# A change to a kernel

A Trainium2 kernel in raw Bass. Each change is traced through the code before it is run; then its result is given, and at the end why.

## The inputs

From the reference program:

~~~python
kernel_name = 'mk_seq_postln_d1_jaxref_r4_5cb9ad'
_drawn_inputs = setup_inputs
def setup_inputs(seed: int=0):
    np.random.seed(seed)
    _w = jnp.asarray
    def _L0_attn_setup():
        import jax, jax.numpy as jnp
        import numpy as np
        B, S, E, H = (2, 512, 256, 16)
        D = E // H
        key = jax.random.key(seed)
        ks = jax.random.split(key, 8)
        hidden_states = jax.random.normal(ks[0], (B, S, E), dtype=jnp.float32)
        Wq = jax.random.normal(ks[1], (E, E), dtype=jnp.float32) * 0.02
        Wk = jax.random.normal(ks[2], (E, E), dtype=jnp.float32) * 0.02
        Wv = jax.random.normal(ks[3], (E, E), dtype=jnp.float32) * 0.02
        bq = jnp.zeros((E,), jnp.float32)
        bk = jnp.zeros((E,), jnp.float32)
        bv = jnp.zeros((E,), jnp.float32)
        eye = jnp.eye(E, dtype=jnp.float32)
        Wfq = eye + jax.random.normal(ks[4], (E, E), dtype=jnp.float32) * 0.02
        Wfk = eye + jax.random.normal(ks[5], (E, E), dtype=jnp.float32) * 0.02
        bfq = jnp.zeros((E,), jnp.float32)
        bfk = jnp.zeros((E,), jnp.float32)
        return dict(hidden_states=hidden_states, Wq=Wq, bq=bq, Wk=Wk, bk=bk, Wv=Wv, bv=bv, Wfq=Wfq, bfq=bfq, Wfk=Wfk, bfk=bfk)
    _L0_attn_in = _L0_attn_setup()
    def _L0_ffn_setup():
        import jax, jax.numpy as jnp
        import numpy as np
        B, S, D, T = (4, 1024, 256, 8)
        key = jax.random.key(seed)
        k1, k2, k3, k4 = jax.random.split(key, 4)
        x = jax.random.normal(k1, (B, S, D), dtype=jnp.float32)
        tile_sigs = jax.random.normal(k2, (T, D), dtype=jnp.float32)
        bound = 1.0 / np.sqrt(D)
        W = jax.random.uniform(k3, (T, D, D), minval=-bound, maxval=bound, dtype=jnp.float32)
        b = jax.random.uniform(k4, (T, D), minval=-bound, maxval=bound, dtype=jnp.float32)
        return {'x': x, 'tile_sigs': tile_sigs, 'W': W, 'b': b}
    _L0_ffn_in = _L0_ffn_setup()
    _d = {'L0_attn_hidden_states': _L0_attn_in['hidden_states'], 'L0_attn_Wq': _L0_attn_in['Wq'], 'L0_attn_bq': _L0_attn_in['bq'], 'L0_attn_Wk': _L0_attn_in['Wk'], 'L0_attn_bk': _L0_attn_in['bk'], 'L0_attn_Wv': _L0_attn_in['Wv'], 'L0_attn_bv': _L0_attn_in['bv'], 'L0_attn_Wfq': _L0_attn_in['Wfq'], 'L0_attn_bfq': _L0_attn_in['bfq'], 'L0_attn_Wfk': _L0_attn_in['Wfk'], 'L0_attn_bfk': _L0_attn_in['bfk'], 'L0_ffn_tile_sigs': _L0_ffn_in['tile_sigs'], 'L0_ffn_W': _L0_ffn_in['W'], 'L0_ffn_b': _L0_ffn_in['b']}
    _x0 = _d['L0_attn_hidden_states']
    _d['L0_attn_hidden_states'] = jax.random.normal(jax.random.fold_in(jax.random.key(seed), 1), (4, 1024, 256), dtype=_x0.dtype)
    del _x0
    return _d
def setup_inputs(seed=0):
    import zlib
    import numpy as np
    out = dict(_drawn_inputs(seed))
    spreads = {'L0_attn_bq': (0.0, 0.8),
     'L0_attn_bk': (0.0, 0.723),
     'L0_attn_bv': (0.0, 0.1),
     'L0_attn_bfq': (0.0, 0.414),
     'L0_attn_bfk': (0.0, 0.8)}
    factors = {'L0_attn_Wq': 3.13, 'L0_attn_Wfq': 3.15}
    for name, (base, spread) in spreads.items():
        noise = np.random.default_rng([zlib.crc32(name.encode()), seed]).standard_normal(out[name].shape)
        drawn = base * np.exp(spread * noise) if base else spread * noise
        out[name] = jnp.asarray(drawn.astype(out[name].dtype))
    for name, factor in factors.items():
        out[name] = (out[name] * factor).astype(out[name].dtype)
    return out
~~~

## The kernel

This version passes the check below. Parts that the changes do not touch are left out, as marked.

~~~python
from contextlib import ExitStack
import concourse.bass as bass
from concourse import mybir
F32 = mybir.dt.float32
F32R = mybir.dt.float32r
F16 = mybir.dt.float16
I32 = mybir.dt.int32
ALU = mybir.AluOpType
ACT = mybir.ActivationFunctionType
AX = mybir.AxisListType.X
P = 128
HEADS = 16
EPS = 1e-5
BATCH = 8
CHUNK = 4
NT = 32
def front_slot(t):
    return 2 * t
def pair_slot(p):
    return 4 * p + 20
def ctx_slot(t):
    return pair_slot(t // 2) + (1 if t % 2 == 0 else 3)
def kv_slot(b):
    return front_slot(BATCH * b + BATCH - 1) + 5
def g_slot(t):
    b = t // BATCH
    return max(front_slot(t) + 3, kv_slot(b - 1) + 2 if b else 0)
GROUP_SIZES = [8, 4, 4, 4, 4, 4, 4]
GROUP_FIRST = [sum(GROUP_SIZES[:g]) for g in range(len(GROUP_SIZES))]
GROUP_MOST = max(GROUP_SIZES)
def group_slot(g):
    return pair_slot((GROUP_FIRST[g] + GROUP_SIZES[g]) // 2 - 1)
CUTS = [16, 24, 28, 32]
ROW_TILES = [8, 8, 4, 19]
PHASE_FIRST = [sum(ROW_TILES[:k]) for k in range(len(CUTS))]
WORD = 8
WORD_FIRST = [sum(-(-c // WORD) for c in ROW_TILES[:k]) for k in range(len(CUTS) + 1)]
EXPERT_TILES = 39
GROUP = 4
CUT_GROUP = [max(g for g in range(len(GROUP_SIZES)) if GROUP_FIRST[g] < c) for c in CUTS]
EARLY_SLOT = 72
PACED = 12
SLOTS = 150
def c_slot(n):
    return EARLY_SLOT + 2 * n if n < PACED else EARLY_SLOT + 2 * PACED + n - PACED
def group_of(n):
    return range(n - n % GROUP, min(n - n % GROUP + GROUP, EXPERT_TILES))
def ends_group(n):
    return n == group_of(n)[-1]
def group_cols(n):
    return slice(group_of(n)[0], group_of(n)[-1] + 1)
NORM_SLOTS = []
# ... lines 53 to 55 left out
def norm_slot(n):
    return NORM_SLOTS[n]
def at(slot_of, count, lag=0):
    out = {}
    for i in range(count):
        out.setdefault(slot_of(i) + lag, []).append(i)
    return out
def build(nc, x, xT, Wq, Wk, WfqT, WfkT, WvT, bq, bk, bv, bfq, bfk, sigsT, W, b, out):
    N, E = x.shape
    X = W.shape[0]
    BATCHES = 4
# ... lines 67 to 70 left out
    HW = E // HEADS
    HH = HEADS // 2
    KVW = P + HH
    ROW = E + 8
    REGION = N + P
    FILL = X * REGION
    WORDS = WORD_FIRST[-1]
    MOST = 24
    PAIRS = NT // 2
    XT_RING, X_RING, E_RING, ET_RING, Y_RING, XS_RING = 4, 16, 4, 11, 8, 8
    rows = nc.dram_tensor("routed_rows", (FILL + P, ROW), F32, kind="Internal").ap()
    with ExitStack() as ctx:
        def sb(name, shape, dt=F32):
            return ctx.enter_context(nc.sbuf_tensor(name, shape, dt))
        def sem(name):
            return ctx.enter_context(nc.semaphore(name))
        def sems(name, n):
            return [sem(f"{name}{i}") for i in range(n)]
        x_sb = sb("x_sb", [P, X_RING, E])
        xT_sb = sb("xT_sb", [P, 2, 2, CHUNK * P])
        xTs = sb("xTs", [P, XT_RING, 2, 2, P], F32R)
        w_sb = sb("w_sb", [P, 2, X * E])
        bias_sb = sb("bias_sb", [P, X * E])
        wkq = sb("wkq", [P, 2, 2, 2, E], F32R)
        wvT_sb = sb("wvT_sb", [P, 2, E])
        bk_row = sb("bk_row", [P, E])
        bq_row = sb("bq_row", [P, E])
        bv_row = sb("bv_row", [P, E])
        w_raw = sb("w_raw", [P, 4, 2, E])
        b_col = sb("b_col", [P, 2, 2])
        b_wide = sb("b_wide", [P, 2, 2, P])
        bf_row = sb("bf_row", [P, 2, E])
        ident = sb("ident", [P, P])
        head_mask = sb("head_mask", [P, HH])
        before = sb("before", [P, P], F16)
        ones = sb("ones", [P, P], F16)
        one_col = sb("one_col", [P, 1])
        ones_x = sb("ones_x", [P, X])
        eps = sb("eps", [P, 1])
        sigs = sb("sigs", [P, 2, X])
        sign_neg = sb("sign_neg", [P, 2, X])
        sign = sb("sign", [P, 2, X])
        iota_i = sb("iota_i", [P, 2 * X], I32)
        iota_j = sb("iota_j", [P, MOST], I32)
        j_f = sb("j_f", [P, MOST])
        falling = sb("falling", [P, GROUP_MOST, X])
        place_value = sb("place_value", [P, WORD])
        filler = sb("filler", [P, ROW])
        neg_s = sb("neg_s", [P, 3, 2, E])
        neg_max = sb("neg_max", [P, 3, 2])
        ek = sb("ek", [P, 2, E])
        zsum = sb("zsum", [P, 2])
        rz = sb("rz", [P, 2])
        ekn = sb("ekn", [P, E_RING, E])
        esum = sb("esum", [P, 2, E])
        gT_sb = sb("gT_sb", [P, 2, E])
        ksum = sb("ksum", [P, 2])
        kv_tmp = sb("kv_tmp", [P, 2, P])
        kvd = sb("kvd", [P, 2, 2, KVW])
        eq = sb("eq", [P, E_RING, E])
        eT_sb = sb("eT_sb", [P, ET_RING, 2, P])
        rden = sb("rden", [P, 2, 2, 2, HH])
        ctxn = sb("ctxn", [P, 2, 2, E])
        y = sb("y", [P, Y_RING, E])
        stats = sb("stats", [P, NT, 6])
        mv = sb("mv", [P, NT, 2])
        lnv = sb("lnv", [P, NT])
        rstd = sb("rstd", [P, NT])
        nmr = sb("nmr", [P, NT])
        x1 = sb("x1", [P, NT, ROW])
        x1T = sb("x1T", [P, 2, 2, 2, P])
        best = sb("best", [P, GROUP_MOST])
        is_best = sb("is_best", [P, GROUP_MOST, X])
        first = sb("first", [P, GROUP_MOST])
        onehot = sb("onehot", [P, 2, 1 + GROUP_MOST, X], F16)
        at_row = sb("at_row", [P, GROUP_MOST, X])
        row_of = sb("row_of", [P, NT], I32)
        count_i = sb("count_i", [P, X], I32)
        tiles_i = sb("tiles_i", [P, X], I32)
        tiles_f = sb("tiles_f", [P, X])
        taken = sb("taken", [P, X])
        avail = sb("avail", [P, X])
        tile_end = sb("tile_end", [P, X])
        used = sb("used", [P, X])
        base = sb("base", [P, X + 1])
        skip = sb("skip", [P, X])
        past = sb("past", [P, MOST, X])
        skipped = sb("skipped", [P, MOST, X])
        off_f = sb("off_f", [P, MOST])
        exp_f = sb("exp_f", [P, MOST])
        packed = sb("packed", [P, MOST])
        packed_f = sb("packed_f", [P, MOST // WORD])
        row_tab = sb("row_tab", [P, EXPERT_TILES + WORD], I32)
        expert_tab = sb("expert_tab", [P, WORDS], I32)
        pad_tab = sb("pad_tab", [P, X], I32)
        xs = sb("xs", [P, XS_RING, ROW])
        xs_id = sb("xs_id", [P, EXPERT_TILES], I32)
        xsT = sb("xsT", [P, 4, 2, P])
        yc = sb("yc", [P, Y_RING, E])
        c_stats = sb("c_stats", [P, EXPERT_TILES, 6])
        c_mv = sb("c_mv", [P, EXPERT_TILES, 2])
        c_lnv = sb("c_lnv", [P, EXPERT_TILES])
        c_rstd = sb("c_rstd", [P, EXPERT_TILES])
        c_nmr = sb("c_nmr", [P, EXPERT_TILES])
        o_sb = sb("o_sb", [P, Y_RING, E])
        assert X ** WORD <= 1 << 24
        low = [ctx.enter_context(nc.psum_tensor(f"bank{i}", [P, 512], F32)) for i in range(3)]
        pair_banks = ctx.enter_context(nc.psum_tensor("pair_banks", [P, 2, 512], F32))
        high = [ctx.enter_context(nc.psum_tensor(f"bank{i}", [P, 512], F32)) for i in range(5, 8)]
        bank = low + [pair_banks[:, i, :] for i in range(2)] + high
        fold_ps, fold_row_ps = bank[2][:, :], bank[6][:, 0:E]
        proj_ps = [bank[i][:, :].rearrange("p (k e) -> p k e", k=2) for i in range(2)]
        eT_ps = bank[2][:, 0:E].rearrange("p (c t) -> p c t", c=2)
        ctx_pair = pair_banks[:, :, 0:2 * KVW].rearrange("p t (h e) -> p t h e", h=2)
        x1T_ps = bank[5][:, :].rearrange("p (t c n) -> p t c n", t=2, c=2)
        score_ps = bank[6][:, 0:GROUP_MOST * X].rearrange("p (t e) -> p t e", t=GROUP_MOST)
        rank_ps = bank[6][:, GROUP_MOST * X:2 * GROUP_MOST * X].rearrange("p (t e) -> p t e", t=GROUP_MOST)
        count_ps = bank[6][:, 2 * GROUP_MOST * X:2 * GROUP_MOST * X + X]
        gT_ps = bank[7][:, :].rearrange("p (c e) -> p c e", c=2)
        kv_ps = bank[7][:, 0:E].rearrange("p (h e) -> p h e", h=2)
        ksum_ps = bank[7][:, E:E + 2]
        def f_bank(n):
            return n % 2 if n < PHASE_FIRST[-1] else (0, 1, 3)[n % 3]
        def xsT_bank(n):
            return (2, 7)[n % 2] if n < PHASE_FIRST[-1] else (2, 7, 4)[n % 3]
        def last_in_bank(bank_of, n):
            same = [m for m in range(n) if bank_of(m) == bank_of(n)]
            return same[-1] if same else None
        def f_ps(n):
            return bank[f_bank(n)][:, 0:E]
        def xsT_ps(n):
            return bank[xsT_bank(n)][:, 0:E].rearrange("p (c t) -> p c t", c=2)
        wk_loaded, wq_loaded, wv_loaded = sem("wk_loaded"), sem("wq_loaded"), sem("wv_loaded")
        sigs_loaded, wx_loaded, fill_stored = sem("sigs_loaded"), sem("wx_loaded"), sem("fill_stored")
        ones_ready, consts, consts_v = sem("ones_ready"), sem("consts"), sem("consts_v")
        sign_step, sign_ready, prep, w_ready = sem("sign_step"), sem("sign_ready"), sem("prep"), sem("w_ready")
        b_widened, fold_ready, fold_high, fold_saved = sem("b_widened"), sem("fold_ready"), sem("fold_high"), sem("fold_saved")
        xT_loaded, x_loaded = sems("xT_loaded", 2), sems("x_loaded", X_RING // CHUNK)
        xTs_high, xTs_ready = sem("xTs_high"), sem("xTs_ready")
        proj_ready, neg_ready, exp_ready = sem("proj_ready"), sem("neg_ready"), sem("exp_ready")
        rz_ready, ekn_ready, g_done, esum_ready = sem("rz_ready"), sem("ekn_ready"), sem("g_done"), sem("esum_ready")
        gT_saved, kv_ready, ksum_ready = sem("gT_saved"), sem("kv_ready"), sem("ksum_ready")
        kv_biased, kvd_ready = sem("kv_biased"), sem("kvd_ready")
        eT_ready, eT_saved, ctx_ready = sem("eT_ready"), sem("eT_saved"), sem("ctx_ready")
        rden_ready, ctxn_ready, y_ready = sem("rden_ready"), sem("ctxn_ready"), sem("y_ready")
        stats_ready, mv_ready, lnv_ready = sem("stats_ready"), sem("mv_ready"), sem("lnv_ready")
        rstd_ready, nmr_ready, x1_ready = sem("rstd_ready"), sem("nmr_ready"), sem("x1_ready")
        x1T_ready, x1T_saved, scored = sem("x1T_ready"), sem("x1T_saved"), sem("scored")
        best_ready, is_best_ready, ranked_best = sem("best_ready"), sem("is_best_ready"), sem("ranked_best")
        first_ready, onehot_ready, rank_ready = sem("first_ready"), sem("onehot_ready"), sem("rank_ready")
        at_row_ready, row_ready, carry_ready = sem("at_row_ready"), sem("row_ready"), sem("carry_ready")
        rows_stored = sems("rows_stored", len(CUTS))
        count_ready, count_read, table_step = sem("count_ready"), sem("count_read"), sem("table_step")
        row_tab_ready, expert_tab_ready = sem("row_tab_ready"), sem("expert_tab_ready")
        pads_ready, pads_stored = sem("pads_ready"), sem("pads_stored")
        xs_loaded, xs_id_saved = sems("xs_loaded", XS_RING), sem("xs_id_saved")
        xsT_ready, xsT_saved = sem("xsT_ready"), sem("xsT_saved")
        f_ready, f_biased, f_stats, f_mv = sem("f_ready"), sem("f_biased"), sem("f_stats"), sem("f_mv")
        f_lnv, f_rstd, f_nmr, f_normed = sem("f_lnv"), sem("f_rstd"), sem("f_nmr"), sem("f_normed")
        out_stored = sems("out_stored", Y_RING)
        CONSTS = 11 + WORD
        def halves(ap):
            return ap.rearrange("(c p) w -> p c w", c=2)
        def in_all(ap):
            return ap.rearrange("(o w) -> o w", o=1).to_broadcast([P, ap.shape[0]])
        def pair_of(p):
            return slice(2 * p, 2 * p + 2)
        def ring_pair(p, ring):
            return slice(2 * p % ring, 2 * p % ring + 2)
        def esums(t):
            return t // BATCH * (BATCH - 1) + max(t % BATCH, 1)
        def phase_of(cut_list, t):
            return min(k for k, cut in enumerate(cut_list) if t < cut)
        def expert_phase(n):
            return max(k for k, first_n in enumerate(PHASE_FIRST) if first_n <= n)
        def starts_word(n):
            return (n - PHASE_FIRST[expert_phase(n)]) % WORD == 0
        def load_experts(engine, n):
            k = expert_phase(n)
            engine.wait_ge(expert_tab_ready, k + 1)
            w = WORD_FIRST[k] + (n - PHASE_FIRST[k]) // WORD
            return engine.value_load(expert_tab[0:1, w:w + 1], min_val=0, max_val=X ** WORD - 1)
        def expert_columns(word, n):
            bits, i = X.bit_length() - 1, (n - PHASE_FIRST[expert_phase(n)]) % WORD
            return bass.ds(((word >> (bits * i)) & (X - 1)) * E, E)
        def projected(t):
            return t + 2 if t else 1
        splits = at(front_slot, NT, -3)
        fronts, ctxs = at(front_slot, NT), at(ctx_slot, NT)
        pairs = at(pair_slot, PAIRS)
        groups = at(group_slot, len(GROUP_SIZES))
        gs, kvs = at(g_slot, NT), at(kv_slot, BATCHES)
        tiles_c, norms_c = at(c_slot, EXPERT_TILES), at(norm_slot, EXPERT_TILES)
        cut_at = {group_slot(g): k for k, g in enumerate(CUT_GROUP)}
        def scatter_slot(t):
            g = max(g for g in range(len(GROUP_SIZES)) if GROUP_FIRST[g] <= t)
            return group_slot(g) + 15 + t - GROUP_FIRST[g]
        scatters = at(scatter_slot, NT)
        block = ctx.enter_context(nc.Block())
        @block.sync
        def _(sp):
            def load_xT(c):
                if c >= 2:
                    sp.wait_ge(xTs_ready, CHUNK * (c - 1))
                sp.dma_start(xT_sb[:, c % 2, :, :], halves(xT[:, c * CHUNK * P:(c + 1) * CHUNK * P])
                             ).then_inc(xT_loaded[c % 2], 16)
            def load_x(c):
                ring = X_RING // CHUNK
                if c >= ring:
                    sp.wait_ge(y_ready, CHUNK // 2 * (c - ring + 1))
                sp.dma_start(x_sb[:, c % ring * CHUNK:c % ring * CHUNK + CHUNK, :],
                             x[c * CHUNK * P:(c + 1) * CHUNK * P, :].rearrange("(t p) e -> p t e", p=P)
                             ).then_inc(x_loaded[c % ring], 16)
            sp.dma_start(w_raw[:, 0], halves(Wk)).then_inc(wk_loaded, 16)
            sp.dma_start(w_raw[:, 1], halves(WfkT)).then_inc(wk_loaded, 16)
            load_xT(0)
            sp.dma_start(w_raw[:, 2], halves(Wq)).then_inc(wq_loaded, 16)
            sp.dma_start(w_raw[:, 3], halves(WfqT)).then_inc(wq_loaded, 16)
            load_x(0)
            load_xT(1)
            load_x(1)
            sp.dma_start(sigs[:, :, :], halves(sigsT)).then_inc(sigs_loaded, 16)
            sp.dma_start(wvT_sb[:, :, :], halves(WvT)).then_inc(wv_loaded, 16)
            sp.dma_start(bv_row[:, :], in_all(bv)).then_inc(wv_loaded, 16)
            for c in range(2, NT // CHUNK):
                load_xT(c)
                load_x(c)
                if c == 3:
                    for h in range(2):
                        sp.dma_start(w_sb[:, h, :].rearrange("p (x e) -> p x e", x=X),
                                     W[:, h * P:(h + 1) * P, :].rearrange("x p e -> p x e")).then_inc(wx_loaded, 16)
                if c == 4:
                    sp.dma_start(bias_sb[:, :], in_all(b.rearrange("x e -> (x e)"))).then_inc(wx_loaded, 16)
            def first_rows(n, count):
                return nc.values_load_multi_w_load_instructions(
                    row_tab[0:1, n:n + count], engines=[mybir.EngineType.SP], min_val=0, max_val=FILL)[1]
            for k, (first_n, count) in enumerate(zip(PHASE_FIRST, ROW_TILES)):
                last = k == len(CUTS) - 1
                if last:
                    sp.wait_ge(pads_ready, 1)
                    for e in range(X):
                        end = sp.value_load(pad_tab[0:1, e:e + 1], min_val=0, max_val=FILL)
                        sp.dma_start(rows[bass.ds(end, P), :], filler[:, :]).then_inc(pads_stored, 16)
                sp.wait_ge(row_tab_ready, k + 1)
                for n in range(first_n, first_n + count):
                    if n % GROUP == 0:
                        start = first_rows(n, GROUP)
                    if n == first_n:
                        sp.wait_ge(rows_stored[k], 16 * (CUTS[k] - (CUTS[k - 1] if k else 0)))
                        if last:
                            sp.wait_ge(pads_stored, 16 * X)
                            sp.wait_ge(fill_stored, 16)
                    if n >= XS_RING and n % GROUP == 0:
                        sp.wait_ge(xs_id_saved, n // GROUP - XS_RING // GROUP + 1)
                    sp.dma_start(xs[:, n % XS_RING, :], rows[bass.ds(start[n % GROUP], P), :]
                                 ).then_inc(xs_loaded[n % XS_RING], 16)
            for slot in range(Y_RING):
                sp.wait_ge(out_stored[slot], 16 * len(range(slot, EXPERT_TILES, Y_RING)))
        @block.gpsimd
        def _(pool):
            pool.memset(ones[:, :], 1.0).then_inc(ones_ready, 1)
            pool.memset(ident[:, :], 0.0).then_inc(consts, 1)
            pool.memset(head_mask[:, :], 1.0).then_inc(consts, 1)
            pool.memset(before[:, :], 1.0).then_inc(consts, 1)
            pool.memset(eps[:, :], EPS).then_inc(consts, 1)
            pool.memset(one_col[:, :], 1.0).then_inc(consts, 1)
            pool.memset(ones_x[:, :], 1.0).then_inc(consts, 1)
            pool.memset(base[:, X:X + 1], float(FILL // P)).then_inc(consts, 1)
            for i in range(WORD):
                pool.memset(place_value[:, i:i + 1], float(X ** i)).then_inc(consts, 1)
            pool.iota(iota_j[:, :], pattern=[[1, MOST]], base=0, channel_multiplier=0).then_inc(consts, 1)
            pool.iota(iota_i[:, 0:X], pattern=[[-1, X]], base=X, channel_multiplier=0).then_inc(consts, 1)
            pool.iota(iota_i[:, X:2 * X], pattern=[[REGION // P, X]], base=0, channel_multiplier=0).then_inc(consts, 1)
            pool.memset(filler[:, :], 0.0).then_inc(consts, 1)
            pool.wait_ge(consts, CONSTS)
            pool.affine_select(out=ident[:, :], in_=ident[:, :], compare_op=ALU.not_equal, fill=1.0, base=0,
                               pattern=[[-1, P]], channel_multiplier=1).then_inc(consts_v, 1)
            pool.affine_select(out=before[:, :], in_=before[:, :], compare_op=ALU.is_ge, fill=0.0, base=-1,
                               pattern=[[1, P]], channel_multiplier=-1).then_inc(consts_v, 1)
            pool.affine_select(out=head_mask[:, :], in_=head_mask[:, :], compare_op=ALU.is_ge, fill=0.0, base=0,
                               pattern=[[-HW, HH]], channel_multiplier=1).then_inc(consts_v, 1)
            pool.iota(filler[:, E:E + 1].bitcast(I32), pattern=[[0, 1]], base=N,
                      channel_multiplier=0).then_inc(consts_v, 1)
            pool.memset(x1[:, :, E:ROW], 0.0).then_inc(consts_v, 1)
            pool.wait_ge(consts_v, 5)
            pool.affine_select(out=head_mask[:, :], in_=head_mask[:, :], compare_op=ALU.is_ge, fill=0.0,
                               base=HW - 1, pattern=[[HW, HH]], channel_multiplier=-1).then_inc(consts_v, 1)
            pool.iota(x1[:, :, E].bitcast(I32), pattern=[[P, NT]], base=0, channel_multiplier=1).then_inc(consts_v, 1)
            pool.dma_start(rows[FILL:FILL + P, :], filler[:, :]).then_inc(fill_stored, 16)
            last_row, last_token = pool.to_reg(FILL + P - 1), pool.to_reg(N - 1)
            pool.wait_ge(consts_v, 7)
            def expert_weights(c):
                pool.wait_ge(wx_loaded, 48)
                v = w_sb[:, c, :].rearrange("p (x e) -> p x e", x=X)[:, :, c * P:(c + 1) * P]
                pool.tensor_tensor(v, v, ident[:, None, :].to_broadcast([P, X, P]), ALU.add).then_inc(w_ready, 1)
            def sum_keys(t):
                b, k = divmod(t, BATCH)
                if k == 0:
                    return
                if k == 1:
                    if b >= 2:
                        pool.wait_ge(kv_ready, b - 1)
                    first_in = ekn[:, (t - 1) % E_RING, :]
                else:
                    pool.wait_ge(esum_ready, esums(t) - 1)
                    first_in = esum[:, b % 2, :]
                pool.wait_ge(ekn_ready, t + 1)
                pool.tensor_tensor(esum[:, b % 2, :], first_in, ekn[:, t % E_RING, :], ALU.add).then_inc(esum_ready, 1)
            def scatter_x1(t):
                g = max(g for g in range(len(GROUP_SIZES)) if GROUP_FIRST[g] <= t)
                pool.wait_ge(row_ready, g + 1)
                pool.wait_ge(x1_ready, t + 1)
                pool.indirect_dma_start(
                    out=rows, out_offset=bass.IndirectOffsetOnAxis(ap=row_of[:, t:t + 1], axis=0),
                    in_=x1[:, t, :], in_offset=None, bounds_check=last_row,
                    oob_is_err=False).then_inc(rows_stored[phase_of(CUTS, t)], 16)
            def scatter_out(n):
                pool.wait_ge(xs_id_saved, n // GROUP + 1)
                pool.wait_ge(f_normed, n + 1)
                pool.indirect_dma_start(
                    out=out, out_offset=bass.IndirectOffsetOnAxis(ap=xs_id[:, n:n + 1], axis=0),
                    in_=o_sb[:, n % Y_RING, :], in_offset=None, bounds_check=last_token,
                    oob_is_err=False).then_inc(out_stored[n % Y_RING], 16)
            for S in range(SLOTS):
                for t in fronts.get(S - 3, ()):
                    sum_keys(t)
                if S in (36, 38):
                    expert_weights((S - 36) // 2)
                for t in scatters.get(S, ()):
                    scatter_x1(t)
                for n in norms_c.get(S, ()):
                    scatter_out(n)
        @block.scalar
        def _(act):
            act.dma_start(b_col[:, 0], bk).then_inc(wk_loaded, 16)
            act.dma_start(bf_row[:, 0], in_all(bfk)).then_inc(wk_loaded, 16)
            act.dma_start(b_col[:, 1], bq).then_inc(wq_loaded, 16)
            act.dma_start(bf_row[:, 1], in_all(bfq)).then_inc(wq_loaded, 16)
            act.preload_act_table_set("natural_log_exp_and_others")
            def save_eT(t):
                act.wait_ge(eT_ready, t + 1)
                if t >= ET_RING:
                    act.wait_ge(ctx_ready, t - ET_RING + 1)
                act.copy(eT_sb[:, t % ET_RING], eT_ps).then_inc(eT_saved, 1)
            def scale_keys(t):
                act.wait_ge(rz_ready, t + 1)
                if t >= E_RING:
                    act.wait_ge(g_done, t - E_RING + 1)
                    act.wait_ge(esum_ready, esums(t - E_RING))
                act.activation(ekn[:, t % E_RING, :], ek[:, t % 2, :], ACT.Copy,
                               scale=rz[:, t % 2:t % 2 + 1]).then_inc(ekn_ready, 1)
            def deviations(p):
                act.wait_ge(mv_ready, p + 1)
                act.activation(lnv[:, pair_of(p)], mv[:, pair_of(p), 1], ACT.Ln, bias=eps[:, 0:1]).then_inc(lnv_ready, 1)
                act.wait_ge(lnv_ready, p + 1)
                act.activation(rstd[:, pair_of(p)], lnv[:, pair_of(p)], ACT.Exp, scale=-0.5).then_inc(rstd_ready, 1)
            def save_x1T(p):
                act.wait_ge(x1T_ready, p + 1)
                if p >= 2:
                    act.wait_ge(scored, p - 1)
                act.copy(x1T[:, p % 2], x1T_ps).then_inc(x1T_saved, 1)
            def save_gT(b):
                act.wait_ge(g_done, BATCH * (b + 1))
                if b:
                    act.wait_ge(kv_ready, b)
                act.copy(gT_sb[:, :, :], gT_ps).then_inc(gT_saved, 1)
            def normalise(t):
                act.wait_ge(nmr_ready, t // 2 + 1)
                act.activation(x1[:, t, 0:E], y[:, t % Y_RING, :], ACT.Identity, scale=rstd[:, t:t + 1],
                               bias=nmr[:, t:t + 1]).then_inc(x1_ready, 1)
            def key_exponents(t):
                act.wait_ge(neg_ready, 2 * t + 1)
                act.activation(ek[:, t % 2, :], neg_s[:, t % 3, 0, :], ACT.Exp, scale=-1.0,
                               bias=neg_max[:, t % 3, 0:1], accum_out=zsum[:, t % 2:t % 2 + 1]).then_inc(exp_ready, 1)
            def query_exponents(t):
                act.wait_ge(neg_ready, 2 * t + 2)
                if t >= E_RING:
                    act.wait_ge(eT_ready, t - E_RING + 1)
                act.activation(eq[:, t % E_RING, :], neg_s[:, t % 3, 1, :], ACT.Exp, scale=-1.0,
                               bias=neg_max[:, t % 3, 1:2]).then_inc(exp_ready, 1)
            def save_xsT(n):
                act.wait_ge(xsT_ready, n + 1)
                if n >= 4:
                    act.wait_ge(f_ready, n - 3)
                act.copy(xsT[:, n % 4], xsT_ps(n)).then_inc(xsT_saved, 1)
                if ends_group(n):
                    first_n, last_n = group_of(n)[0], group_of(n)[-1]
                    act.copy(xs_id[:, group_cols(n)],
                             xs[:, first_n % XS_RING:last_n % XS_RING + 1, E].bitcast(I32)).then_inc(xs_id_saved, 1)
            def expert_deviations(n):
                cols = group_cols(n)
                act.wait_ge(f_mv, n // GROUP + 1)
                act.activation(c_lnv[:, cols], c_mv[:, cols, 1], ACT.Ln, bias=eps[:, 0:1]).then_inc(f_lnv, 1)
                act.wait_ge(f_lnv, n // GROUP + 1)
                act.activation(c_rstd[:, cols], c_lnv[:, cols], ACT.Exp, scale=-0.5).then_inc(f_rstd, 1)
            def normalise_expert(n):
                slot = n % Y_RING
                act.wait_ge(f_nmr, n // GROUP + 1)
                if n >= Y_RING:
                    act.wait_ge(out_stored[slot], 16 * (n // Y_RING))
                act.activation(o_sb[:, slot, :], yc[:, slot, :], ACT.Identity, scale=c_rstd[:, n:n + 1],
                               bias=c_nmr[:, n:n + 1]).then_inc(f_normed, 1)
            act.wait_ge(consts_v, 7)
            for S in range(SLOTS):
                for p in pairs.get(S - 7, ()):
                    deviations(p)
                for t in fronts.get(S - 1, ()):
                    scale_keys(t)
                for t in fronts.get(S - 3, ()):
                    save_eT(t)
                for p in pairs.get(S - 10, ()):
                    save_x1T(p)
                for b in kvs.get(S + 1, ()):
                    save_gT(b)
                for p in pairs.get(S - 8, ()):
                    normalise(2 * p)
                    normalise(2 * p + 1)
                for t in fronts.get(S, ()):
                    key_exponents(t)
                    query_exponents(t)
                for n in tiles_c.get(S - 1, ()):
                    save_xsT(n)
                for n in tiles_c.get(S - 5, ()):
                    if ends_group(n):
                        expert_deviations(n)
                for n in norms_c.get(S, ()):
                    normalise_expert(n)
        @block.vector
        def _(dve):
            def widen(i, loaded):
                dve.wait_ge(loaded, 64)
                dve.tensor_copy(b_wide[:, i], b_col[:, i, :, None].to_broadcast([P, 2, P])).then_inc(b_widened, 1)
            def save_fold(i, row):
                wc = wkq[:, :, :, i, :]
                fold = fold_ps.rearrange("p (c f) -> p c f", c=2)
                dve.wait_ge(fold_ready, 2 * i + 1)
                dve.tensor_copy(wc[:, 0], fold).then_inc(fold_high, 1)
                dve.wait_ge(fold_high, i + 1)
                dve.tensor_tensor(wc[:, 1], fold, wc[:, 0], ALU.subtract).then_inc(fold_saved, 1)
                dve.wait_ge(fold_ready, 2 * i + 2)
                dve.tensor_tensor(row[:, :], fold_row_ps, bf_row[:, i], ALU.add).then_inc(fold_saved, 1)
            def signs():
                dve.wait_ge(sigs_loaded, 16)
                dve.tensor_scalar(sign_neg[:, :, :], sigs[:, :, :], 0.0, None, ALU.is_lt).then_inc(sign_step, 1)
                dve.wait_ge(sign_step, 1)
                dve.scalar_tensor_tensor(out=sign[:, :, :].rearrange("p c x -> p (c x)"),
                                         in0=sigs[:, :, :].rearrange("p c x -> p (c x)"), scalar=0.0,
                                         in1=sign_neg[:, :, :].rearrange("p c x -> p (c x)"), op0=ALU.is_gt,
                                         op1=ALU.subtract).then_inc(sign_ready, 1)
            def tables_start():
                dve.tensor_copy(falling[:, :, :], iota_i[:, None, 0:X].to_broadcast([P, GROUP_MOST, X])).then_inc(prep, 1)
                dve.tensor_copy(onehot[:, 0, 0, :], iota_i[:, X:2 * X]).then_inc(prep, 1)
                dve.tensor_copy(taken[:, :], iota_i[:, X:2 * X]).then_inc(prep, 1)
                dve.tensor_copy(j_f[:, :], iota_j[:, :]).then_inc(prep, 1)
            def split(t):
                part = xT_sb[:, t // CHUNK % 2, :, t % CHUNK * P:(t % CHUNK + 1) * P]
                if t % CHUNK == 0:
                    dve.wait_ge(xT_loaded[t // CHUNK % 2], 16 * (t // CHUNK // 2 + 1))
                if t >= XT_RING:
                    dve.wait_ge(proj_ready, t - XT_RING + 2)
                dve.tensor_copy(xTs[:, t % XT_RING, 0], part).then_inc(xTs_high, 1)
                dve.wait_ge(xTs_high, t + 1)
                dve.tensor_tensor(xTs[:, t % XT_RING, 1], part, xTs[:, t % XT_RING, 0],
                                  ALU.subtract).then_inc(xTs_ready, 1)
            def maximum(t, i):
                dve.wait_ge(proj_ready, projected(t) + (1 if i and not t else 0))
                if t >= 3:
                    dve.wait_ge(exp_ready, 2 * (t - 3) + 2)
                dve.tensor_tensor_reduce(neg_s[:, t % 3, i, :], proj_ps[t % 2][:, i, :], (bk_row, bq_row)[i][:, :],
                                         -1.0, 3.0e38, ALU.add, ALU.min,
                                         neg_max[:, t % 3, i:i + 1]).then_inc(neg_ready, 1)
            def key_scale(t):
                dve.wait_ge(exp_ready, 2 * t + 1)
                if t >= 2:
                    dve.wait_ge(ekn_ready, t - 1)
                dve.reciprocal(rz[:, t % 2:t % 2 + 1], zsum[:, t % 2:t % 2 + 1]).then_inc(rz_ready, 1)
# ... lines 547 to 566 left out
            def denominators(p):
                dve.wait_ge(ctx_ready, 2 * p + 2)
                dve.reciprocal(rden[:, p % 2], ctx_pair[:, :, :, P:KVW]).then_inc(rden_ready, 1)
            def divide(p):
                dve.wait_ge(rden_ready, p + 1)
                dve.tensor_tensor(ctxn[:, p % 2].rearrange("p t (h w) -> p (t h) w", w=HW),
                                  ctx_pair[:, :, :, 0:P],
                                  rden[:, p % 2].rearrange("p t c h -> p (t c h)")[:, :, None]
                                  .to_broadcast([P, 2 * HEADS, HW]), ALU.mult).then_inc(ctxn_ready, 1)
            def add_tokens(p):
                dve.wait_ge(ctxn_ready, p + 1)
                if 2 * p >= Y_RING:
                    dve.wait_ge(x1_ready, 2 * p + 2 - Y_RING)
                dve.tensor_tensor(y[:, ring_pair(p, Y_RING), :], ctxn[:, p % 2], x_sb[:, ring_pair(p, X_RING), :],
                                  ALU.add).then_inc(y_ready, 1)
            def statistics(t):
                dve.wait_ge(y_ready, t // 2 + 1)
                dve.bn_stats(stats[:, t, :], y[:, t % Y_RING, :]).then_inc(stats_ready, 1)
            def moments(p):
                dve.wait_ge(stats_ready, 2 * p + 2)
                dve.bn_aggr(mv[:, 2 * p, :], stats[:, 2 * p, :])
                dve.bn_aggr(mv[:, 2 * p + 1, :], stats[:, 2 * p + 1, :]).then_inc(mv_ready, 1)
            def shifts(p):
                dve.wait_ge(rstd_ready, p + 1)
                dve.scalar_tensor_tensor(out=nmr[:, pair_of(p)], in0=mv[:, pair_of(p), 0], scalar=-1.0,
                                         in1=rstd[:, pair_of(p)], op0=ALU.mult, op1=ALU.mult).then_inc(nmr_ready, 1)
# ... lines 593 to 628 left out
            def step(instruction):
                table_steps[0] += 1
                instruction.then_inc(table_step, 1)
            def stepped():
                dve.wait_ge(table_step, table_steps[0])
# ... lines 634 to 703 left out
            def add_bias(n, word):
                dve.wait_ge(f_ready, n + 1)
                if n >= Y_RING:
                    dve.wait_ge(f_normed, n - Y_RING + 1)
                dve.tensor_tensor(yc[:, n % Y_RING, :], f_ps(n), bias_sb[:, expert_columns(word, n)],
                                  ALU.add).then_inc(f_biased, 1)
            def expert_shifts(n):
                cols = group_cols(n)
                dve.wait_ge(f_rstd, n // GROUP + 1)
                dve.scalar_tensor_tensor(out=c_nmr[:, cols], in0=c_mv[:, cols, 0], scalar=-1.0,
                                         in1=c_rstd[:, cols], op0=ALU.mult, op1=ALU.mult).then_inc(f_nmr, 1)
            def expert_statistics(n):
                dve.wait_ge(f_biased, n + 1)
                dve.bn_stats(c_stats[:, n, :], yc[:, n % Y_RING, :]).then_inc(f_stats, 1)
            def expert_moments(n):
                for i in group_of(n):
                    dve.wait_ge(f_stats, i + 1)
                    last = dve.bn_aggr(c_mv[:, i, :], c_stats[:, i, :])
                last.then_inc(f_mv, 1)
# ... lines 723 to 790 left out
        def _(pe):
            def fold(i, loaded):
                pe.wait_ge(loaded, 64)
                for c in range(2):
                    for m in range(2):
                        last = pe.matmul(fold_ps[:, c * E:(c + 1) * E], w_raw[:, 2 * i, m, c * P:(c + 1) * P],
                                         w_raw[:, 2 * i + 1, m, :], start=(m == 0), stop=(m == 1))
                last.then_inc(fold_ready, 1)
                pe.wait_ge(b_widened, i + 1)
                for m in range(2):
                    last = pe.matmul(fold_row_ps, b_wide[:, i, m, :], w_raw[:, 2 * i + 1, m, :],
                                     start=(m == 0), stop=(m == 1))
                last.then_inc(fold_ready, 1)
            def keep_warm(count):
                for _ in range(count):
                    pe.matmul(bank[2][:, :], ones[:, :], ones[:, None, :].to_broadcast([P, 4, P]),
                              start=True, stop=True)
            def project(t, part):
                pe.wait_ge(xTs_ready, t + 1)
                if t >= 2:
                    pe.wait_ge(neg_ready, 2 * (t - 2) + 2)
                for xi, wi in ((0, 0), (0, 1), (1, 0)):
                    for c in range(2):
                        last = pe.matmul(proj_ps[t % 2][:, part, :], xTs[:, t % XT_RING, xi, c, :],
                                         wkq[:, wi, c, part, :], start=(xi + wi + c == 0), stop=((xi, c) == (1, 1)))
                last.then_inc(proj_ready, 1)
# ... lines 817 to 842 left out
            def query_transposes(t):
                pe.wait_ge(exp_ready, 2 * t + 2)
                if t:
                    pe.wait_ge(eT_saved, t)
                for c in range(2):
                    last = pe.transpose(eT_ps[:, c, :], eq[:, t % E_RING, c * P:(c + 1) * P], ident[:, :])
                last.then_inc(eT_ready, 1)
            def contexts(t):
                pe.wait_ge(eT_saved, t + 1)
                if t >= 2:
                    pe.wait_ge(ctxn_ready, t // 2)
                if t % BATCH == 0:
                    pe.wait_ge(kvd_ready, 3 * (t // BATCH + 1))
                for h in range(2):
                    last = pe.matmul(ctx_pair[:, t % 2, h, :], eT_sb[:, t % ET_RING, h, :],
                                     kvd[:, t // BATCH % 2, h, :], start=True, stop=True)
                last.then_inc(ctx_ready, 1)
            def token_transposes(p):
                pe.wait_ge(x1_ready, 2 * p + 2)
                if p:
                    pe.wait_ge(x1T_saved, p)
                for t in range(2):
                    for c in range(2):
                        last = pe.transpose(x1T_ps[:, t, c, :], x1[:, 2 * p + t, c * P:(c + 1) * P], ident[:, :])
                last.then_inc(x1T_ready, 1)
            def scores(p):
                g = max(g for g in range(len(GROUP_SIZES)) if GROUP_FIRST[g] <= 2 * p)
                pe.wait_ge(x1T_saved, p + 1)
                if p == 0:
                    pe.wait_ge(sign_ready, 1)
                if g:
                    pe.wait_ge(at_row_ready, g)
                counted = len([k for k in range(len(CUTS)) if group_slot(CUT_GROUP[k]) + 15 < pair_slot(p) + 11])
                if counted:
                    pe.wait_ge(count_read, counted)
                for t in range(2):
                    for c in range(2):
                        last = pe.matmul(score_ps[:, 2 * p + t - GROUP_FIRST[g], :], x1T[:, p % 2, t, c, :],
                                         sign[:, c, :], start=(c == 0), stop=(c == 1))
                last.then_inc(scored, 1)
            def ranks(g):
                size = GROUP_SIZES[g]
                hot = onehot[:, g % 2]
                pe.wait_ge(onehot_ready, g + 1)
                if g == 0:
                    pe.wait_ge(prep, 4)
                else:
                    pe.wait_ge(carry_ready, g)
                pe.matmul(rank_ps[:, 0:size, :], before[:, :], hot[:, 1:1 + size, :], start=True, stop=False)
                for i in range(size - 1):
                    pe.matmul(rank_ps[:, i + 1:size, :], ones[:, :],
                              hot[:, 1 + i:2 + i, :].to_broadcast([P, size - 1 - i, X]), start=False, stop=False)
                pe.matmul(rank_ps[:, 0:size, :], ones[:, :], hot[:, 0:1, :].to_broadcast([P, size, X]),
                          start=False, stop=True).then_inc(rank_ready, 1)
            def counts(k):
                g = CUT_GROUP[k]
                pe.wait_ge(carry_ready, g + 1)
                pe.wait_ge(at_row_ready, g + 1)
                pe.matmul(count_ps, ones[:, :], onehot[:, 1 - g % 2, 0, :], start=True, stop=True
                          ).then_inc(count_ready, 1)
            def expert_transposes(n):
                pe.wait_ge(xs_loaded[n % XS_RING], 16 * (n // XS_RING + 1))
                m = last_in_bank(xsT_bank, n)
                if m is not None:
                    pe.wait_ge(xsT_saved, m + 1)
                elif xsT_bank(n) == 7:
                    pe.wait_ge(kv_biased, 2 * BATCHES)
                elif xsT_bank(n) == 2:
                    pe.wait_ge(eT_saved, NT)
                else:
                    pe.wait_ge(ctxn_ready, PAIRS)
                for c in range(2):
                    last = pe.transpose(xsT_ps(n)[:, c, :], xs[:, n % XS_RING, c * P:(c + 1) * P], ident[:, :])
                last.then_inc(xsT_ready, 1)
            def expert_products(n, word):
                pe.wait_ge(xsT_saved, n + 1)
                m = last_in_bank(f_bank, n)
                if m is not None:
                    pe.wait_ge(f_biased, m + 1)
                elif f_bank(n) < 2:
                    pe.wait_ge(neg_ready, 2 * NT)
                else:
                    pe.wait_ge(ctxn_ready, PAIRS)
                for c in range(2):
                    last = pe.matmul(f_ps(n), xsT[:, n % 4, c, :], w_sb[:, c, expert_columns(word, n)],
                                     start=(c == 0), stop=(c == 1))
                last.then_inc(f_ready, 1)
            pe.wait_ge(ones_ready, 1)
            keep_warm(9)
            fold(0, wk_loaded)
            pe.wait_ge(fold_saved, 1)
            project(0, 0)
            pe.wait_ge(fold_saved, 2)
            fold(1, wq_loaded)
            pe.wait_ge(fold_saved, 4)
            pe.wait_ge(neg_ready, 1)
            project(0, 1)
            pe.wait_ge(consts_v, 7)
            word = None
            for S in range(SLOTS):
                for t in fronts.get(S, ()):
                    if t:
                        project(t, slice(0, 2))
                for t in gs.get(S, ()):
                    key_products(t)
                for t in fronts.get(S - 3, ()):
                    query_transposes(t)
                for t in ctxs.get(S, ()):
                    contexts(t)
                for p in pairs.get(S - 9, ()):
                    token_transposes(p)
                for p in pairs.get(S - 11, ()):
                    scores(p)
                for b in kvs.get(S, ()):
                    key_values(b)
                for g in groups.get(S - 13, ()):
                    ranks(g)
                if S - 15 in cut_at:
                    counts(cut_at[S - 15])
                for n in tiles_c.get(S, ()):
                    if n == 0:
                        pe.wait_ge(w_ready, 2)
                    expert_transposes(n)
                for n in tiles_c.get(S - 2, ()):
                    if starts_word(n):
                        word = load_experts(pe, n)
                    expert_products(n, word)
def kernel(**inputs):
    import numpy as np
    import concourse.bacc as bacc
    from concourse.bass_utils import run_bass_kernel_spmd
    a = {k.split("_", 2)[2]: np.asarray(v) for k, v in inputs.items()}
    B, S, E = a["hidden_states"].shape
    flat = a["hidden_states"].reshape(B * S, E)
    laid = {
        "x": flat, "xT": flat.T,
        "Wq": a["Wq"], "Wk": a["Wk"],
        "WfqT": a["Wfq"].T, "WfkT": a["Wfk"].T,
        "WvT": a["Wv"].T,
        "bq": a["bq"].reshape(2, P).T, "bk": a["bk"].reshape(2, P).T, "bv": a["bv"], "bfq": a["bfq"], "bfk": a["bfk"],
        "sigsT": a["tile_sigs"].T, "W": a["W"], "b": a["b"],
    }
    laid = {k: np.ascontiguousarray(v) for k, v in laid.items()}
    nc = bacc.Bacc("TRN2", target_bir_lowering=False, num_devices=1)
    aps = {k: nc.dram_tensor(f"in_{k}", v.shape, mybir.dt.from_np(v.dtype), kind="ExternalInput").ap()
           for k, v in laid.items()}
    out = nc.dram_tensor("out", (B * S, E), F32, kind="ExternalOutput").ap()
    build(nc, out=out, **aps)
    r = run_bass_kernel_spmd(nc, [{f"in_{k}": v for k, v in laid.items()}], core_ids=[0])
    return r.results[0]["out"].reshape(B, S, E)
~~~

## The check

Each version is built for the chip and then run in the instruction-level simulator with its race detector on. The run must end, and the outputs must be finite and agree with the reference within bounds. A version can fail by a data race, a semaphore race, a deadlock, NaN or inf, wrong values, a read of memory that it has not written, or a refusal by the build. The simulator fills memory that was never written with NaN and refuses most reads of bytes that still belong to an earlier tile.

## Change 1, to the kernel above

~~~diff
--- before.py
+++ after.py
@@ -202,6 +202,7 @@
             return bank[xsT_bank(n)][:, 0:E].rearrange("p (c t) -> p c t", c=2)
         wk_loaded, wq_loaded, wv_loaded = sem("wk_loaded"), sem("wq_loaded"), sem("wv_loaded")
         sigs_loaded, wx_loaded, fill_stored = sem("sigs_loaded"), sem("wx_loaded"), sem("fill_stored")
+        bias_loaded = sem("bias_loaded")
         ones_ready, consts, consts_v = sem("ones_ready"), sem("consts"), sem("consts_v")
         sign_step, sign_ready, prep, w_ready = sem("sign_step"), sem("sign_ready"), sem("prep"), sem("w_ready")
         b_widened, fold_ready, fold_high, fold_saved = sem("b_widened"), sem("fold_ready"), sem("fold_high"), sem("fold_saved")
@@ -295,12 +296,12 @@
             for c in range(2, NT // CHUNK):
                 load_xT(c)
                 load_x(c)
-                if c == 3:
+                if c == 2:
                     for h in range(2):
                         sp.dma_start(w_sb[:, h, :].rearrange("p (x e) -> p x e", x=X),
                                      W[:, h * P:(h + 1) * P, :].rearrange("x p e -> p x e")).then_inc(wx_loaded, 16)
-                if c == 4:
-                    sp.dma_start(bias_sb[:, :], in_all(b.rearrange("x e -> (x e)"))).then_inc(wx_loaded, 16)
+                if c == 3:
+                    sp.dma_start(bias_sb[:, :], in_all(b.rearrange("x e -> (x e)"))).then_inc(bias_loaded, 16)
             def first_rows(n, count):
                 return nc.values_load_multi_w_load_instructions(
                     row_tab[0:1, n:n + count], engines=[mybir.EngineType.SP], min_val=0, max_val=FILL)[1]
@@ -360,7 +361,7 @@
             last_row, last_token = pool.to_reg(FILL + P - 1), pool.to_reg(N - 1)
             pool.wait_ge(consts_v, 7)
             def expert_weights(c):
-                pool.wait_ge(wx_loaded, 48)
+                pool.wait_ge(wx_loaded, 32)
                 v = w_sb[:, c, :].rearrange("p (x e) -> p x e", x=X)[:, :, c * P:(c + 1) * P]
                 pool.tensor_tensor(v, v, ident[:, None, :].to_broadcast([P, X, P]), ALU.add).then_inc(w_ready, 1)
             def sum_keys(t):
@@ -394,8 +395,8 @@
             for S in range(SLOTS):
                 for t in fronts.get(S - 3, ()):
                     sum_keys(t)
-                if S in (36, 38):
-                    expert_weights((S - 36) // 2)
+                if S in (18, 20):
+                    expert_weights((S - 18) // 2)
                 for t in scatters.get(S, ()):
                     scatter_x1(t)
                 for n in norms_c.get(S, ()):
@@ -961,6 +962,7 @@
                     counts(cut_at[S - 15])
                 for n in tiles_c.get(S, ()):
                     if n == 0:
+                        pe.wait_ge(bias_loaded, 16)
                         pe.wait_ge(w_ready, 2)
                     expert_transposes(n)
                 for n in tiles_c.get(S - 2, ()):
~~~

### Trace

1. The diff, in order.
 - A new semaphore `bias_loaded` is made.
 - The two W loads into `w_sb`, each adding 16 to `wx_loaded`, move from `c == 3` to `c == 2`.
 - The `bias_sb` load moves from `c == 4` to `c == 3` and adds 16 to `bias_loaded` instead of `wx_loaded`.
 - Pool's `expert_weights` waits for 32 instead of 48.
 - Its slots move from 36 and 38 to 18 and 20.
 - PE gains `pe.wait_ge(bias_loaded, 16)` at `n == 0`, in front of `pe.wait_ge(w_ready, 2)`.

2. Does the extra semaphore fit? Summing the printed declarations: 50 up to `nmr_ready` counting the new one and the rings of 2 and 4, then `x1_ready` to `count_ready` and the tables bring it to about 76, `xs_loaded` and `xs_id_saved` to 85, the rest with `out_stored` to about 103. The Trainium skill gives 256 per NeuronCore, of which some are reserved, so there is likely space. No SBUF or PSUM tensor is added.

3. Can SP issue the W loads at `c == 2`? Before them, `load_xT(2)` waits `xTs_ready >= 4`. That takes `split(0)` to `split(3)`; all four lie in chunk 0, issued earlier, and `t >= XT_RING` is false for them, so none of them has a `proj_ready` wait of its own. `load_x(2)` has `c >= ring` false (ring is 4), so no wait. The W loads themselves have no wait. At `c == 3`, `load_xT(3)` waits `xTs_ready >= 8`, that is `split(7)`, which waits `proj_ready >= 5`. The bias load follows it. At `c == 4`, the waits for 12 and `y_ready >= 2` now come after the bias load instead of before it. Everything moved sits behind fewer waits than before.

4. Is `wx_loaded >= 32` complete? The printed producers are `h = 0` and `h = 1`, 16 each, total 32. The value 32 is reached only when both DMAs have added their full 16. The skill's DMA page warns that partial counts of two DMAs on one semaphore can mix, yet the wait is for the full sum, so no mixing satisfies it early. Both halves have landed before the first Pool add.

5. Could Pool stall at S=18 in a cycle? `fronts.get(15)` is empty, since front slots are even; the last `sum_keys` before is t=7 at S=17. Pool then waits for W. W hangs on `xTs_ready >= 4` alone, produced by DVE from chunk 0. Even if DVE or ACT is stopped by missing `esum_ready` (`scale_keys(t)` for `t >= 4` waits on `esums(t - 4)`), splits 0 to 3 are at slots -3, -1, 1 and 3 in the `splits` table; the printed `splits` map uses lag -3. Sums through t=7 are already issued, so ACT up to t=11 is served. The W transfer finishes on its own and Pool continues. S=20 repeats the same wait, already met.

6. Do the earlier adds touch something not ready? `v` is `w_sb[:, c, ...]` at columns `c*P` to `(c+1)*P` of each expert, written by the W DMA. `ident` is completed under `consts_v`, for which Pool waits 7 before the slot loop, and that covers cross-core writes. The output is F32 in SBUF on Pool, with the same operands as before. Slot 18 gives c=0 and slot 20 gives c=1, disjoint halves. The first scatter is slot 32 + 15 = 47, so no work there changes place. A negative or third value of c cannot arise.

7. Does PE read complete weights? `w_ready` reaches 2 after both adds; PE waits 2 at S=72 before tile 0, and `expert_products(0)` follows at S=74. The unmodified columns of `w_sb` are ordered too: both DMAs, then Pool's wait, then `w_ready`, then PE.

8. Who now orders `bias_sb` against `add_bias`? DVE waits `f_ready >= n + 1`; for n=0 that is 1. The increment is attached to PE's last matmul of `expert_products(0)`, issued after the new `bias_loaded >= 16` wait on PE. The chain is DMA, `bias_loaded`, PE wait, matmul completion, `f_ready`, DVE read. For n=20 or n=38 the same earlier PE wait covers it, as the load happens once. A matmul cannot be dispatched past a wait preceding it in the PE stream; the queue's pull-ahead concerns LDWEIGHTS, which read `xs` or `xsT` and never the bias.

9. Is the PE wait reachable? The bias DMA is issued once `xTs_ready >= 8`, long before expert tile 0, and that needs nothing from expert work. `bias_loaded` has one producer and one waiter value, equal to the total, so no other increment meets it.

10. Other users of `wx_loaded`: the printed lines have only the Pool wait. Lines left out, including parts of `tables` and `route`, cannot be checked for a second one; an unseen wait for 48 would hang, but nothing printed suggests it.

11. Weighing: the riskiest access is DVE's read of `bias_sb`, which lost its path through Pool; `pe.wait_ge(bias_loaded, 16)` ahead of all products replaces it. No fault was met, so the forecast is a pass.

Verdict before the run: it passes the check (chance of passing: 95 in 100).

### Result

The version passed the check. It also gave the right result on a Trainium2 chip.

## Why change 1 passed

A near version failed with a semaphore race:

~~~text
SemaphoreRace: Pool (I-852) waits for semaphore $104 wx_loaded >= 32, which can be met by SP (I-66) (incremented it to 16), SP (I-67) (incremented it to 32) and also by SP (I-67) (incremented it to 32), SP (I-71) (incremented it to 48): on hardware the wait may pass after either.
~~~

From that version to this one:

~~~diff
--- before.py
+++ after.py
@@ -203,4 +203,5 @@
         wk_loaded, wq_loaded, wv_loaded = sem("wk_loaded"), sem("wq_loaded"), sem("wv_loaded")
         sigs_loaded, wx_loaded, fill_stored = sem("sigs_loaded"), sem("wx_loaded"), sem("fill_stored")
+        bias_loaded = sem("bias_loaded")
         ones_ready, consts, consts_v = sem("ones_ready"), sem("consts"), sem("consts_v")
         sign_step, sign_ready, prep, w_ready = sem("sign_step"), sem("sign_ready"), sem("prep"), sem("w_ready")
@@ -301,5 +302,5 @@
                                      W[:, h * P:(h + 1) * P, :].rearrange("x p e -> p x e")).then_inc(wx_loaded, 16)
                 if c == 3:
-                    sp.dma_start(bias_sb[:, :], in_all(b.rearrange("x e -> (x e)"))).then_inc(wx_loaded, 16)
+                    sp.dma_start(bias_sb[:, :], in_all(b.rearrange("x e -> (x e)"))).then_inc(bias_loaded, 16)
             def first_rows(n, count):
                 return nc.values_load_multi_w_load_instructions(
@@ -962,5 +963,5 @@
                 for n in tiles_c.get(S, ()):
                     if n == 0:
-                        pe.wait_ge(wx_loaded, 48)
+                        pe.wait_ge(bias_loaded, 16)
                         pe.wait_ge(w_ready, 2)
                     expert_transposes(n)
~~~

The easiest place to break is Pool's early `pool.wait_ge(wx_loaded, 32)`. In this version only the two W loads add to `wx_loaded`, 16 each, so 32 is its full total and both halves of `w_sb` have landed.

In the near version `bias_sb`'s load, issued at `c == 3`, also added 16 to `wx_loaded`. SP issued it without waiting for the W loads or for Pool's adds. The message says 32 can be met by I-66 and I-67, or by I-67 (to 32) and I-71 (to 48); I-71 is the bias load, the only other SP instruction there that adds to `wx_loaded`. Pool could then add `ident` to a half of `w_sb` that was still arriving. The DMA page supports this: completion is not FIFO, and loads sharing a semaphore can fill each other's count.

`.then_inc(bias_loaded, 16)` removes that third producer. DVE's bias read keeps an order through `pe.wait_ge(bias_loaded, 16)` on PE, then the product's `f_ready`, then `dve.wait_ge(f_ready, n + 1)`.

In the original kernel all three loads also shared `wx_loaded`, but Pool waited for 48, the full total. The deciding rule, from the message and the DMA page, is that a wait below the total of unordered increments does not name which loads finished.

The trace in hindsight. Step 4 decided it: two producers, total 32, "so no mixing satisfies it early". Step 8 closed the bias read through PE.

Step 2 is false: "50 up to `nmr_ready` counting the new one" should be 49. Its later totals are also high: "about 76" is 73 through `pads_stored`, "85" is 82 through `xs_id_saved`, and "about 103" is 100. That is below the 256 on the core, of which some are reserved, and the version passed, so the conclusion stands.

Step 10 rests on left-out lines; the pass settles its doubt about an unseen wait for 48, which could never be met. Step 5 takes the early splits from the printed map, while the DVE code that issues them is left out; the pass shows that no hang followed.

To carry over. When a wait is lowered to take in only some DMA loads, check that the semaphore's concurrent increments come from those loads alone, and that every load moved to its own semaphore still has a wait ahead of its reader.
